# A change to a kernel

A Trainium2 kernel in Tile. Each change is traced through the code before it is run; then its result is given, and at the end why.

## The inputs

From the reference program:

~~~python
kernel_name = 'mk_conv_attn_hybrid_d4_conv_nchw128_5daa79'
~~~

The reference program's inputs, by name, type and shape:

~~~text
x: float32 [4, 128, 48, 48]
L0_conv_ln1_g: float32 [128]
L0_conv_ln1_b: float32 [128]
L0_conv_in_proj_w: float32 [512, 128]
L0_conv_conv_w: float32 [256, 1, 3, 3]
L0_conv_conv_b: float32 [256]
L0_conv_x_proj_w: float32 [4, 40, 256]
L0_conv_dt_w: float32 [4, 256, 8]
L0_conv_dt_b: float32 [4, 256]
L0_conv_A_logs: float32 [4, 256, 16]
L0_conv_Ds: float32 [4, 256]
L0_conv_outn_g: float32 [256]
L0_conv_outn_b: float32 [256]
L0_conv_out_proj_w: float32 [128, 256]
L1_conv_w_off: float32 [27, 128, 3, 3]
L1_conv_b_off: float32 [27]
L1_conv_weight: float32 [128, 128, 3, 3]
L1_conv_gamma: float32 [128]
L1_conv_beta: float32 [128]
L1_conv_run_mean: float32 [128]
L1_conv_run_var: float32 [128]
L2_attn_tok_W: float32 [128, 128]
L2_attn_tok_b: float32 [128]
L2_attn_ln1_g: float32 [8, 128]
L2_attn_ln1_b: float32 [8, 128]
L2_attn_Wq: float32 [8, 128, 128]
L2_attn_bq: float32 [8, 128]
L2_attn_Wk: float32 [8, 128, 128]
L2_attn_bk: float32 [8, 128]
L2_attn_Wv: float32 [8, 128, 128]
L2_attn_bv: float32 [8, 128]
L2_attn_Wo: float32 [8, 128, 128]
L2_attn_bo: float32 [8, 128]
L2_attn_ln2_g: float32 [8, 128]
L2_attn_ln2_b: float32 [8, 128]
L2_attn_W1: float32 [8, 128, 512]
L2_attn_b1: float32 [8, 512]
L2_attn_W2: float32 [8, 512, 128]
L2_attn_b2: float32 [8, 128]
L2_attn_proj: float32 [8, 44, 16]
L2_attn_enc_lin_W: float32 [128, 10]
L2_attn_enc_lin_b: float32 [10]
L2_attn_dec_lin_W: float32 [10, 128]
L2_attn_dec_lin_b: float32 [128]
L2_ffn_gate_w: float32 [64, 128]
L2_ffn_gate_b: float32 [64]
L2_ffn_weight1: float32 [64, 129, 512]
L2_ffn_weight2: float32 [64, 513, 128]
L3_attn_qkv_w: float32 [384, 128]
L3_attn_qkv_b: float32 [384]
L3_attn_out_w: float32 [128, 128]
L3_attn_out_b: float32 [128]
L3_ffn_gate_w: float32 [64, 128]
L3_ffn_gate_b: float32 [64]
L3_ffn_weight1: float32 [64, 129, 512]
L3_ffn_weight2: float32 [64, 513, 128]
~~~

## The kernel

This version passes the check below. Parts that the changes do not touch are left out, as marked.

~~~python
from contextlib import ExitStack
import numpy as np
import concourse.bass as bass
import concourse.tile as tile
from concourse import mybir
from concourse.masks import make_identity
F32 = mybir.dt.float32
I32 = mybir.dt.int32
AF = mybir.ActivationFunctionType
ALU = mybir.AluOpType
AX = mybir.AxisListType
PSUM = bass.MemoryType.PSUM
DRAM = bass.MemoryType.DRAM
P = 128
NB = 4
C = 128
HW = 48
L = HW * HW
NT = L // P
BLK = 384
NBLK = L // BLK
G3 = BLK // P
DI = 256
ND = DI // P
NS = 16
NR = 8
NK = 4
CH = 768
# ... lines 29 to 39 left out
FCH = -(-NH2 * NF // P)
VW = DH2 + 1
# ... lines 42 to 45 left out
TOPK = 8
# ... lines 47 to 49 left out
DH3 = C // NH3
NP3 = NH3 // 2
# ... lines 52 to 55 left out
class Env:
    def __init__(self, ctx, tc):
        self.tc, self.nc = tc, tc.nc
        nc = self.nc
        self.const = ctx.enter_context(tc.tile_pool(name="const", bufs=1))
        self.ident = self.const.tile([P, P], F32, name="ident")
# ... lines 62 to 75 left out
CT = 512
HBUF = 3
HB = BLK // 2
def _layer0(ctx, env, dr, io, table, offs):
    nc, tc, ident = env.nc, env.tc, env.ident
    cp = ctx.enter_context(tc.tile_pool(name="l0c", bufs=1))
    wp = ctx.enter_context(tc.tile_pool(name="l0w", bufs=1))
    sp = ctx.enter_context(tc.tile_pool(name="l0s", bufs=2))
# ... lines 84 to 86 left out
    py = ctx.enter_context(tc.tile_pool(name="l0y", bufs=1, space=PSUM))
# ... lines 88 to 113 left out
    one = cp.tile([P, 1], F32, name="one")
# ... lines 115 to 118 left out
    nc.vector.reduce_sum(dsum, Ds, axis=AX.X)
# ... lines 120 to 264 left out
    def prepare(x, before_it):
        k, at = x.k, x.at
# ... lines 267 to 281 left out
        def projected(s):
            nc.scalar.copy(t["xd"][:, bass.ts(s, BLK)], t.pop("pp"))
            if s == CH // BLK - 1:
                x.rows = dr.tile([NS, CH], F32, name="rows", bufs=2)
# ... lines 286 to 303 left out
        def parts(s, d):
# ... lines 305 to 330 left out
        def total(d, which):
# ... lines 332 to 375 left out
    def spread(x, n):
# ... lines 377 to 396 left out
    def times_b(x, n, engine):
        if engine is nc.gpsimd:
            h = sp.tile([P, ND, CH], F32, name="h", bufs=HBUF)
            x.__dict__.setdefault("h", {})[n] = h
            own = slice(x.ct, x.ct + CT)
            nc.gpsimd.tensor_mul(h[:, 1, own], x.du[:, 1, own], x.rB[n][:, own])
        elif engine is nc.vector:
            own = slice(x.cv, x.cv + CH - CT)
            b = x.rB.pop(n)[:, own].unsqueeze(1).to_broadcast([P, ND, CH - CT])
            nc.vector.tensor_mul(x.h[n][:, :, own], x.du[:, :, own], b)
# ... lines 407 to 416 left out
    def scan(x, n, d, part=None):
        h, da = x.h[n][:, d, :], x.dA[n, d]
        b, first = h, 0.0
        if x.before is not None:
            first = x.before.carry[:, d, n : n + 1]
        if part == 0:
            own = slice(x.ct, x.ct + CT)
            h, da, b = h[:, own], da[:, own], b0
        elif part == 1:
            own = slice(x.cv, x.cv + CH - CT)
            i = CT - 1 if x.k < 2 else CH - CT
            first = h[:, i : i + 1]
            h, da = h[:, own], da[:, own]
# ... lines 430 to 435 left out
    def keep(x, n):
        if x.ci < NCH - 1:
            end = CH - 1 if x.k < 2 else 0
            nc.gpsimd.tensor_copy(x.carry[:, :, n : n + 1], x.h[n][:, :, end : end + 1])
    def turn(x, n, q):
        tt = ps.tile([P, 2, DI], F32, name="ps", tag="ps")
        for m in range(2):
            for d in range(ND):
                nc.tensor.transpose(
                    tt[:, m, bass.ts(d, P)], x.h[n][:, d, bass.ts(2 * q + m, P)], ident
# ... lines 446 to 452 left out
    def back(x, n, q):
        for m in range(2):
            hs = x.hs.pop((n, q, m))
            for d in range(ND):
                nc.tensor.matmul(
                    yp[:, q, (2 * d + m) * P : (2 * d + m + 1) * P],
                    hs[:, bass.ts(d, P)],
                    ident,
# ... lines 461 to 466 left out
    def take(x, q):
        if q == 0:
            x.ys = sp.tile([P, ND, CH], F32, name="ys", bufs=1)
        nc.scalar.copy(
            x.ys[:, :, q * 2 * P : (q + 1) * 2 * P],
            yp[:, q, :].rearrange("p (d f) -> p d f", d=ND),
        )
    def collect(x, d):
# ... lines 475 to 480 left out
        else:
            dst = y[:, d, x.at : x.at + CH]
        if x.k == 0:
            nc.vector.scalar_tensor_tensor(
                dst,
                u_hw[:, d, x.at : x.at + CH],
# ... lines 487 to 495 left out
    def after(im, j):
# ... lines 497 to 510 left out
        def turn_y(g0, g1):
            t["pt"] = pt = psum(P, g1 - g0, DI)
            for g in range(g0, g1):
                for d in range(ND):
                    nc.tensor.transpose(
                        pt[:, g - g0, bass.ts(d, P)], t["yb"][:, d, bass.ts(g, P)], ident
                    )
        def turned(g0, g1):
            if g0 == 0:
                t["yt"] = sp.tile([P, G3, DI], F32, name="yt", bufs=1)
            nc.scalar.copy(t["yt"][:, g0:g1, :], t.pop("pt"))
            if g1 == G3:
                t["first"], t["second"] = standardise(t["yt"])
        def back_y(d):
            t["pt"] = pt = psum(P, BLK)
            for g in range(G3):
                nc.tensor.transpose(pt[:, bass.ts(g, P)], t["yt"][:, g, bass.ts(d, P)], ident)
        def normed(d):
# ... lines 529 to 534 left out
            nc.scalar.activation(
                t["yn"][:, d, :],
                t.pop("pt"),
# ... lines 538 to 550 left out
        def gate_out(d):
            if d == 0:
                t["z"] = sp.tile([P, ND, BLK], F32, name="yb" if banks else "yt", bufs=1)
            nc.scalar.copy(t["z"][:, d, :], t.pop("pz"))
# ... lines 555 to 565 left out
        def added():
            nc.vector.tensor_add(t["xb"], t["xb"], t.pop("po"))
            nc.gpsimd.tensor_copy(rows_of(pads[0], j), by_row(t["xb"]))
        def to_table():
            t["pt"] = pt = psum(P, G3, P)
            for g in range(G3):
                nc.tensor.transpose(pt[:, g, :], t["xb"][:, bass.ts(g, P)], ident)
        def out():
            xt = sp.tile([P, G3, C], F32, name="xt")
            nc.scalar.copy(xt, t.pop("pt"))
            nc.sync.dma_start(im.tok[cols, :].rearrange("(g p) c -> p g c", p=P), xt)
            if j == NBLK - 1:
# ... lines 578 to 606 left out
    def offsets(im, j):
        t = {}
        def own(*shape):
            return pu.tile(list(shape), F32, name="pu", tag="pu") if banks else psum(*shape)
        def third(i, n):
            if n == 0:
                t["pp"] = own(NOFF, HB)
            taps(t["pp"], woT, pads[0], 2 * j + i, 3 * n, 3 * n + 3)
        def rows(i):
# ... lines 616 to 622 left out
            nc.scalar.activation(
                t["fo"][:, bass.ts(i, HB)], t.pop("pp"), AF.Identity, bias=bo
            )
        def turn():
            t["pt"] = pt = own(P, G3, NOFF)
            for g in range(G3):
                nc.tensor.transpose(
                    pt[:, g, :], t["fo"][:, bass.ts(g, P)], ident[:NOFF, :NOFF]
                )
        def out():
            ft = sp.tile([P, G3, NOFF], F32, name="ft")
            nc.vector.tensor_copy(ft, t.pop("pt"))
            i0 = im.b * NT + j * G3
            nc.sync.dma_start(offs[:, i0 : i0 + G3, :], ft)
        return [
# ... lines 638 to 640 left out
            lambda: (rows(0), third(1, 0)),
            lambda: third(1, 1),
            lambda: third(1, 2),
            lambda: rows(1),
# ... lines 645 to 647 left out
    def post(im):
        if banks:
            lists = [f(im, j) for f in (after, offsets) for j in range(NBLK)]
            starts = [6 * j for j in range(NBLK)]
            starts += [9 * j + 23 for j in range(NBLK)]
            return merged(lists, starts)
        return merged([after(im, j) for j in range(NBLK)], 18) + chained(
            [offsets(im, j) for j in range(NBLK)]
        )
    images = [Image(b) for b in range(NB)]
    pieces = [Piece(images[b], *p) for b in range(NB) for p in PIECES]
# ... lines 659 to 663 left out
    class Lane:
        def __init__(self, items, places):
            self.items, self.places, self.at, self.done = items, places, 0, 0
        def go(self):
            self.at += 1
            while self.done * self.places < len(self.items) * min(self.at, self.places):
                self.items[self.done]()
                self.done += 1
    with tc.manual_schedule(engines=ORDERED):
        free = [(pf, "pf"), (ps, "ps"), (ps, "ps")]
        banks += free
        for s in pre(images[0]):
# ... lines 676 to 681 left out
        for g in range(2):
            do(spread, g)
# ... lines 684 to 692 left out
        for g in range(len(pieces) * NS + 2):
# ... lines 694 to 697 left out
            if (p, n) == (0, 5) and b < NB:
                if b:
                    items = post(images[b - 1])
# ... lines 701 to 707 left out
            if (p, n) == (5, 0) and b + 1 < NB:
                lanes["image"] = Lane(pre(images[b + 1]), 3 * 6 * NS)
# ... lines 710 to 715 left out
            do(spread, g + 2)
# ... lines 717 to 721 left out
            if ended:
                take(ended, 2)
            do(turn, g - 1, 2)
            do(back, g - 1, 0)
            if ending:
                take(ending, 0)
            fill()
            do(back, g - 1, 1)
            if ending:
                take(ending, 1)
# ... lines 732 to 742 left out
        for s in post(images[-1]):
            s()
def layer1(env, io, table, offs, T):
    with ExitStack() as ctx:
        _layer1(ctx, env, io, table, offs, T)
def _layer1(ctx, env, io, table, offs, T):
    nc, tc, ident = env.nc, env.tc, env.ident
    cp = ctx.enter_context(tc.tile_pool(name="l1c", bufs=1))
    sp = ctx.enter_context(tc.tile_pool(name="l1s", bufs=2))
    ps = ctx.enter_context(tc.tile_pool(name="l1p", bufs=3, space=PSUM))
    po = ctx.enter_context(tc.tile_pool(name="l1o", bufs=2, space=PSUM))
# ... lines 754 to 757 left out
    def row(name):
        t = cp.tile([P, C], F32, name=name)
        nc.scalar.dma_start(t, io[name].to_broadcast([P, C]))
# ... lines 761 to 770 left out
    for b in range(NB):
# ... lines 772 to 804 left out
        for i in range(NT):
            sT = sp.tile([P, TAPS, P], F32, name="sT")
            for t0 in range(0, TAPS, 3):
                pt = ps.tile([P, 3, P], F32, name="pt")
                for t in range(t0, t0 + 3):
                    g = sp.tile([P, 4 * C], F32, name="g", bufs=8)
                    j = i * TAPS + t
                    nc.gpsimd.indirect_dma_start(
# ... lines 813 to 815 left out
                        in_offset=bass.IndirectOffsetOnAxis(ap=idx[:, j : j + 1], axis=0),
                    )
                    gw = sp.tile([P, 4, C], F32, name="gw", bufs=4)
                    nc.vector.tensor_mul(
                        gw,
                        g.rearrange("p (q c) -> p q c", c=C),
                        wq[:, i, t, :].unsqueeze(2).to_broadcast([P, 4, C]),
                    )
                    for q in range(4):
                        nc.tensor.matmul(
                            pt[:, t - t0, :], gw[:, q, :], ident, start=q == 0, stop=q == 3
# ... lines 827 to 832 left out
            nc.scalar.activation(T[:, b * NT + i, :], out, AF.Relu)
def normed_T(env, sp, ps, src, mean, rstd, i0, out, scale=1.0, bias=None):
# ... lines 835 to 847 left out
    for g in range(G3):
        nc.tensor.transpose(pt[:, bass.ts(g, P)], xn[:, g, :], env.ident)
    if bias is None:
# ... lines 851 to 853 left out
def layer2(env, io, T):
    with ExitStack() as ctx:
        _layer2(ctx, env, io, T)
NBL = NB * NBLK
# ... lines 858 to 862 left out
def _layer2(ctx, env, io, T):
    nc, tc, ident, ones = env.nc, env.tc, env.ident, env.ones_row
    cp = ctx.enter_context(tc.tile_pool(name="l2c", bufs=1))
    wp = ctx.enter_context(tc.tile_pool(name="l2w", bufs=2))
    bp = ctx.enter_context(tc.tile_pool(name="l2b", bufs=3))
    sp = ctx.enter_context(tc.tile_pool(name="l2s", bufs=2))
    dr = ctx.enter_context(tc.tile_pool(name="l2d", bufs=1, space=DRAM))
    ps = ctx.enter_context(tc.tile_pool(name="l2p", bufs=7, space=PSUM))
    pcp = ctx.enter_context(tc.tile_pool(name="l2pc", bufs=1, space=PSUM))
# ... lines 872 to 878 left out
    cos = load("l2_cos", [P, L])
    sin = load("l2_sin", [P, L])
    sq_sum = load("l2_sqsum", [P, NH2])
    own = load("l2_own", [P, FCH, NH2, VW])
# ... lines 883 to 887 left out
    nc.sync.dma_start(dec_b[:, 0, :], io["l2_dec_b"].to_broadcast([P, C]))
    tok_w = load("l2_tok_w", [P, C])
    tok_b = cp.tile([P, 1, C], F32, name="tok_b")
    nc.sync.dma_start(tok_b[:, 0, :], io["l2_tok_b"].to_broadcast([P, C]))
# ... lines 892 to 898 left out
    h = T
    kept = dr.tile([P, NB * NT, C], F32, name="kept")
    def chunk(c):
        return slice(c * P, min((c + 1) * P, NF * NH2))
    def at(b, j):
        return slice(b * NT + j * G3, b * NT + (j + 1) * G3)
# ... lines 905 to 933 left out
    def transposed(xn, pt):
        for g in range(G3):
            nc.tensor.transpose(pt[:, bass.ts(g, P)], xn[:, g, :], ident)
    pe = bp.tile([P, NT, C], F32, name="dk")
    nc.scalar.dma_start(pe, io["l2_pe"])
    nc.gpsimd.tensor_add(pe, pe, tok_b.to_broadcast([P, NT, C]))
    st1 = []
    for b in range(NB):
        first = stats()
        for j in range(NBLK):
            nc.sync.dma_start(kept[:, at(b, j), :], h[:, at(b, j), :])
# ... lines 945 to 947 left out
        for j in range(NBLK):
# ... lines 949 to 955 left out
            nc.vector.tensor_add(h[:, at(b, j), :], pp, pe[:, j * G3 : (j + 1) * G3, :])
            measure(st1[b], b, j)
        finish(st1[b], 0, NT)
    def weights(i):
# ... lines 960 to 967 left out
        w["rows"] = weight("rows", [1, 2, C])
        w["col"] = lambda c: cols[:, i, c : c + 1]
        return w
    def prepare(w):
# ... lines 972 to 977 left out
        rows = w["rows"]
        pb = psum(1, C)
        nc.tensor.matmul(pb, w["col"](BV), w["wo"], start=True, stop=True)
        nc.vector.tensor_add(rows[:, 0, :], rows[:, 0, :], pb)
        pb = psum(P, 2, C)
        nc.tensor.matmul(pb, ones, rows.rearrange("p r c -> p (r c)"), start=True, stop=True)
        w["bias"] = wp.tile([P, 2, C], F32, name="bias")
        nc.scalar.copy(w["bias"], pb)
    def biased(w, r, b, j):
        hb = h[:, at(b, j), :]
        nc.gpsimd.tensor_add(hb, hb, w["bias"][:, r : r + 1, :].to_broadcast([P, G3, C]))
    def rotated(w, name, b0, b1, xT, j):
        a = bass.ts(j, BLK)
        pa, pb = psum(P, BLK), psum(P, BLK)
        nc.tensor.matmul(pa, w[name], xT, start=True, stop=True)
        nc.tensor.matmul(pb, w[name + "r"], xT, start=True, stop=True)
# ... lines 994 to 996 left out
        nc.vector.scalar_tensor_tensor(q, pa, b0, cos[:, a], op0=ALU.add, op1=ALU.mult)
        nc.scalar.activation(sq, pa, AF.Square, bias=b0)
        nc.vector.scalar_tensor_tensor(r, pb, b1, sin[:, a], op0=ALU.add, op1=ALU.mult)
        nc.gpsimd.tensor_add(q, q, r)
        return q, sq
    class Layer:
        def __init__(self, i, first):
# ... lines 1004 to 1006 left out
            self.second = [stats() for b in range(NB)]
            self.after = [stats() for b in range(NB)]
            self.image = [{} for b in range(NB)]
            self.block = {}
    def block(y, n):
        b, j = divmod(n, NBLK)
# ... lines 1013 to 1017 left out
    def k1(y, n):
        t, s, b, j = block(y, n)
        col = y.w["col"]
        if j % (NBLK // 2) == 0:
            s.setdefault("dk", []).append(bp.tile([P, NT // 2, NH2 * NF], F32, name="dk"))
            s.setdefault("v", []).append(bp.tile([P, NT // 2, NH2, VW], F32, name="v"))
        if j == 0:
            s["kmax"] = sp.tile([P, NT, NH2], F32, name="kmax")
            s["xs"] = sp.tile([P, NBLK], F32, name="xs")
# ... lines 1027 to 1041 left out
    def k3(y, n):
        t, s, b, j = block(y, n)
        t0 = j * G3 % (NT // 2)
        dk, v = s["dk"][2 * j // NBLK], s["v"][2 * j // NBLK]
# ... lines 1046 to 1054 left out
        for g in range(G3):
# ... lines 1056 to 1059 left out
            nc.vector.reduce_max(
                s["kmax"][:, i, :], pd.rearrange("p (h m) -> p h m", m=NF), axis=AX.X
            )
        for g in range(G3):
            nc.vector.tensor_mul(
                vt[:, g, :, :DH2],
                pv[:, g, :C].rearrange("p (h d) -> p h d", d=DH2),
                vt[:, g, :, DH2:].to_broadcast([P, NH2, DH2]),
            )
    def largest_keys(s):
        km = sp.tile([P, NH2], F32, name="km")
        top = sp.tile([NH2, 1], F32, name="top")
        wide = sp.tile([NH2, NH2], F32, name="wide")
        s["kall"] = sp.tile([P, NH2], F32, name="kall")
        def tokens():
            nc.vector.reduce_max(km, s["kmax"].rearrange("p t h -> p h t"), axis=AX.X)
            xs = sp.tile([P, 1], F32, name="xs1")
            nc.vector.reduce_sum(xs, s["xs"], axis=AX.X)
# ... lines 1078 to 1081 left out
        def partitions():
            pt = psum(NH2, P)
            nc.tensor.transpose(pt, km, ident)
            nc.vector.reduce_max(top, pt, axis=AX.X)
            nc.vector.tensor_scalar(
                wide, ident[:NH2, :NH2], top, -1.0, op0=ALU.mult, op1=ALU.mult
            )
        def spread():
            pt = psum(P, NH2)
            nc.tensor.matmul(pt, ones8, wide, start=True, stop=True)
# ... lines 1092 to 1094 left out
        return [wait, wait, partitions, spread]
# ... lines 1096 to 1099 left out
    def context(y, s, c):
# ... lines 1101 to 1114 left out
        nc.vector.tensor_mul(s["kv"][:n, c, :], out, own[:n, c].rearrange("p h d -> p (h d)"))
    def q0(y, n):
        t, s, b, j = block(y, n)
        col = y.w["col"]
        t["q"], t["qsq"] = rotated(y.w, "wq", col(BQ), col(BQS), t.pop("xT"), j)
    def q1(y, n):
        t, s, b, j = block(y, n)
        for g in range(G3):
# ... lines 1123 to 1127 left out
            mx = sp.tile([P, NH2], F32, name="mx", bufs=4)
            nc.vector.reduce_max(mx, dd, axis=AX.X)
            nc.vector.tensor_add(mx, mx, pd[:, NH2 * NF :])
            e = e_bufs[g][:, : NH2 * NF]
            nc.vector.tensor_sub(
                e.rearrange("p (h m) -> p h m", m=NF),
                dd,
                mx.unsqueeze(2).to_broadcast([P, NH2, NF]),
            )
            nc.scalar.activation(e, e, AF.Exp)
    def q2(y, n):
        t, s, b, j = block(y, n)
        t["eT"] = []
        for g in range(G3):
            pt = psum(P, FCH, P)
            for c in range(FCH):
                nc.tensor.transpose(pt[:, c, :], e_bufs[g][:, bass.ts(c, P)], ident)
# ... lines 1145 to 1147 left out
    def q3(y, n):
# ... lines 1149 to 1164 left out
        nc.vector.tensor_mul(
            t["o"].rearrange("p g (h d) -> p (g h) d", d=DH2),
            pnv[:, :, :DH2],
            rd.to_broadcast([P, G3 * NH2, DH2]),
# ... lines 1169 to 1175 left out
    def q5(y, n):
# ... lines 1177 to 1182 left out
        nc.vector.tensor_add(h[:, at(b, j), :], h[:, at(b, j), :], pp)
# ... lines 1184 to 1205 left out
    def f3(y, n):
# ... lines 1207 to 1217 left out
        nc.vector.tensor_add(h[:, at(b, j), :], h[:, at(b, j), :], pp)
# ... lines 1219 to 1224 left out
    def m0(y, n):
# ... lines 1226 to 1229 left out
        transposed(h[:, at(b, j), :], pt)
# ... lines 1231 to 1240 left out
    def m2(y, n):
# ... lines 1242 to 1247 left out
        nc.vector.tensor_add(h[:, at(b, j), :], pp, dec_b.to_broadcast([P, G3, C]))
# ... lines 1249 to 1261 left out
    def whole(y, n):
        if n % NBLK == NBLK - 1:
            s = y.image[n // NBLK]
# ... lines 1265 to 1267 left out
    def some(count):
        for _ in range(count):
            if pieces:
                pieces.pop(0)()
# ... lines 1272 to 1304 left out
    for b in range(NB):
        for j in range(NBLK):
            t = sp.tile([P, G3, C], F32, name="r")
            nc.sync.dma_start(t, kept[:, at(b, j), :])
            th = sp.tile([P, G3, C], F32, name="eT", bufs=G3)
            nc.scalar.activation(th, h[:, at(b, j), :], AF.Tanh)
            nc.vector.tensor_add(T[:, at(b, j), :], t, th)
def experts(env, io, pre, T, out=None):
    with ExitStack() as ctx:
        _experts(ctx, env, io, pre, T, out)
def _experts(ctx, env, io, pre, T, final):
    nc, tc, ident = env.nc, env.tc, env.ident
    cp = ctx.enter_context(tc.tile_pool(name=pre + "c", bufs=1))
    wp = ctx.enter_context(tc.tile_pool(name=pre + "w", bufs=4))
    sp = ctx.enter_context(tc.tile_pool(name=pre + "s", bufs=2))
    ps = ctx.enter_context(tc.tile_pool(name=pre + "p", bufs=8, space=PSUM))
    w1_io, w2_io = io[pre + "w1"], io[pre + "w2"]
    npair = NB // 2
# ... lines 1323 to 1333 left out
    xh = cp.tile([P, NB * NT, C], F32, name="xh")
    G = cp.tile([P, npair, L], F32, name="G")
    pooled = cp.tile([P, NE, QC], F32, name="pooled")
    nc.gpsimd.memset(pooled, 0.0)
    oT = cp.tile([P, NB, NE], F32, name="oT")
    image = [{} for b in range(NB)]
    def measure(b):
        t = image[b]
        def tiles(i0):
            if i0 == 0:
                t["st"] = sp.tile([P, NT, nc.vector.BN_STATS_DIM], F32, name="st")
                t["mv"] = sp.tile([P, NT, nc.vector.BN_AGGR_DIM], F32, name="mv", bufs=NB)
                t["rstd"] = sp.tile([P, NT], F32, name="rstd", bufs=NB)
                t["shift"] = sp.tile([P, NT], F32, name="shift", bufs=NB)
            for i in range(i0, i0 + G3):
                nc.vector.bn_stats(out=t["st"][:, i, :], in_=T[:, b * NT + i, :])
# ... lines 1350 to 1358 left out
    def gates(q):
        t = {}
        def norm(j):
            for r in range(2):
                b = 2 * q + r
                m = image[b]
                for g in range(G3):
                    i = j * G3 + g
                    src, dst = T[:, b * NT + i, :], xh[:, b * NT + i, :]
# ... lines 1368 to 1380 left out
        def turn(j):
            t[j] = []
            for r in range(2):
                pt = psum(P, BLK)
                for g in range(G3):
                    i = (2 * q + r) * NT + j * G3 + g
                    nc.tensor.transpose(pt[:, bass.ts(g, P)], xh[:, i, :], ident)
# ... lines 1388 to 1393 left out
        def project(j):
            pg = psum(P, BLK)
            for r, xT in enumerate(t.pop(j)):
# ... lines 1397 to 1400 left out
        def step(j):
            if j + 1 < NBLK:
                norm(j + 1)
            if 0 <= j < NBLK:
# ... lines 1405 to 1407 left out
        return [lambda j=j: step(j) for j in range(-1, NBLK + 1)]
    def select(q):
        p = G[:, q, :]
        t = {}
        def largest():
            t["top"] = sp.tile([P, TOPK], F32, name="top")
            nc.vector.max(out=t["top"], in_=p)
            t["mx"] = sp.tile([P, 1], F32, name="mx")
            nc.vector.tensor_scalar_mul(t["mx"], t["top"][:, :1], -1.0)
        def exps():
            t["total"] = sp.tile([P, 1], F32, name="total")
            nc.scalar.activation(t["top"], t["top"], AF.Exp, bias=t["mx"])
            nc.scalar.activation(p, p, AF.Exp, bias=t["mx"], accum_out=t["total"])
        def rest():
            nc.vector.reciprocal(t["total"], t["total"])
            t["rest"] = sp.tile([P, L], F32, name="rest", bufs=1)
            nc.vector.match_replace(
                out=t["rest"], in_to_replace=t["top"], in_values=p, imm_value=0.0
            )
            t["GT"] = sp.tile([P, NT, P], F32, name="GT", bufs=1)
        def keep(j):
            a = bass.ts(j // 2, 2 * BLK)
            if j % 2 == 0:
                nc.vector.tensor_sub(p[:, a], p[:, a], t["rest"][:, a])
                nc.vector.tensor_scalar_mul(p[:, a], p[:, a], t["total"])
            pt = psum(P, G3, P)
            for g in range(G3):
                nc.tensor.transpose(pt[:, g, :], p[:, bass.ts(j * G3 + g, P)], ident)
# ... lines 1436 to 1448 left out
        return (
            [largest, exps, rest]
            + [lambda j=j: keep(j) for j in range(NBLK)]
            + [lambda r=r: pool(r) for r in range(2)]
        )
    class Group:
# ... lines 1455 to 1462 left out
        def own(self, g):
            e = self.e0 + g
            return ident[:NE, e : e + 1].to_broadcast([NE, QC])
        def hidden(self):
# ... lines 1467 to 1475 left out
            for g in range(EG):
                nc.tensor.matmul(
                    ph[g * QC : (g + 1) * QC, :], self.own(g), b1, start=False, stop=True
# ... lines 1479 to 1481 left out
        def turned(self):
            pt = psum(P, NHC, P)
            for c in range(NHC):
                nc.tensor.transpose(pt[:, c, :], self.h[:, :, c], ident)
            self.hT = sp.tile([P, NHC, P], F32, name="hT")
            nc.vector.tensor_copy(self.hT, pt)
        def output(self):
# ... lines 1489 to 1498 left out
            for g in range(EG):
                nc.tensor.matmul(
                    po[g * QC : (g + 1) * QC, :], self.own(g), b2, start=False, stop=True
# ... lines 1502 to 1504 left out
        def keep(self):
            pt = psum(P, EG, QC)
            nc.tensor.transpose(pt.rearrange("p g t -> p (g t)"), self.o4, ident)
            nc.vector.tensor_copy(
                oT[:, :, self.e0 : self.e0 + EG].rearrange("p b e -> p e b"), pt[:, :, :NB]
            )
    def turn_T(tT, n):
        pt = psum(P, BLK)
        for g in range(G3):
            nc.tensor.transpose(pt[:, bass.ts(g, P)], T[:, n * G3 + g, :], ident)
# ... lines 1515 to 1525 left out
    with tc.manual_schedule(engines=ORDERED):
# ... lines 1527 to 1531 left out
        if final is not None:
            tT = cp.tile([P, NB * L], F32, name="tT", tag="xh")
        last, turns = None, 0
        for n in range(NE // EG + 1):
# ... lines 1536 to 1544 left out
            while tT is not None and turns * (NE // EG) < NB * NBLK * n:
# ... lines 1546 to 1548 left out
        for q in range(npair):
            pt = psum(P, C)
            both_oT = oT[:, 2 * q : 2 * q + 2, :].rearrange("p b e -> p (b e)")
            nc.tensor.transpose(pt, both_oT, ident)
            o = sp.tile([P, C], F32, name="o")
            nc.scalar.copy(o, pt)
            halves = [slice(r * NE, (r + 1) * NE) for r in range(2)]
            for j in range(NBLK):
                pp = [psum(P, BLK) for r in range(2)]
                if final is None:
# ... lines 1559 to 1565 left out
                                stop=True,
                            )
                    for r in range(2):
                        i0 = (2 * q + r) * NT + j * G3
                        dst = T[:, i0 : i0 + G3, :].rearrange("p g c -> p (g c)")
                        nc.vector.tensor_add(dst, dst, pp[r])
                    continue
                for r, half in enumerate(halves):
                    nc.tensor.matmul(
                        pp[r], o[half, :], G[half, q, bass.ts(j, BLK)], start=True, stop=True
                    )
                for r in range(2):
                    b = 2 * q + r
                    res = sp.tile([P, BLK], F32, name="res", tag=f"xT{r}")
                    nc.vector.tensor_add(res, tT[:, bass.ts(b * NBLK + j, BLK)], pp[r])
                    nc.sync.dma_start(final[b][:, bass.ts(j, BLK)], res)
# ... lines 1582 to 1587 stand in the diff
    cp = ctx.enter_context(tc.tile_pool(name="l3c", bufs=1))
    bp = ctx.enter_context(tc.tile_pool(name="l3b", bufs=2))
    sp = ctx.enter_context(tc.tile_pool(name="l3s", bufs=2))
    ps = ctx.enter_context(tc.tile_pool(name="l3p", bufs=1, space=PSUM))
    pa = ctx.enter_context(tc.tile_pool(name="l3a", bufs=1, space=PSUM))
    pb = ctx.enter_context(tc.tile_pool(name="l3x", bufs=2, space=PSUM))
    po = ctx.enter_context(tc.tile_pool(name="l3o", bufs=1, space=PSUM))
    def load(name, shape):
        t = cp.tile(shape, F32, name=name)
        nc.sync.dma_start(t, io[name])
        return t
    def psum(*shape):
        return ps.tile(list(shape), F32, name="ps", tag="ps")
    w_qk = load("l3_wqk", [P, 2, NP3, P])
    b_qk = load("l3_bqk", [P, 2, NP3])
    w_v = load("l3_wv", [P, C])
    v_b = load("l3_v_b", [P, 1])
    oT_w = load("l3_owT", [P, C])
    o_b = load("l3_ob", [1, C])
    bias = cp.tile([P, 1, C], F32, name="bias")
    later = load("l3_later", [P, P])
    spread = [cp.tile([P, G3, P], F32, name=f"spread{i}") for i in range(NP3)]
    values = [cp.tile([P, NT, NH3, 2 * DH3], F32, name=f"v{i}") for i in range(2)]
    class Image:
        def __init__(self, b):
            self.b = b
            self.T = T[:, b * NT : (b + 1) * NT, :]
            self.v = values[b % 2]
    def normed(im):
        t = {}
        def some(g0):
            if g0 == 0:
# ... lines 1620 to 1622 left out
                im.q = bp.tile([P, NP3, L], F32, name="q")
                im.k = bp.tile([P, NP3, L], F32, name="k")
            for g in range(g0, g0 + G3):
                nc.vector.bn_stats(out=t["st"][:, g, :], in_=im.T[:, g, :])
# ... lines 1627 to 1631 left out
    def prepare(im, j):
        at = bass.ts(j, BLK)
        t = {}
        def norm():
            t["xn"] = sp.tile([P, G3, C], F32, name="xn")
            for g in range(G3):
                i = j * G3 + g
                nc.vector.tensor_scalar(
                    t["xn"][:, g, :],
                    im.T[:, i, :],
# ... lines 1642 to 1646 left out
        def turn():
            own = im.T[:, j * G3 : (j + 1) * G3, :]
            nc.gpsimd.tensor_add(own, own, bias.to_broadcast([P, G3, C]))
            pt = psum(P, BLK)
            for g in range(G3):
                nc.tensor.transpose(pt[:, bass.ts(g, P)], t["xn"][:, g, :], ident)
            t["xT"] = sp.tile([P, BLK], F32, name="xT")
            nc.scalar.copy(t["xT"], pt)
        def project(s, p):
            pq = psum(P, BLK)
            nc.tensor.matmul(pq, w_qk[:, s, p, :], t["xT"], start=True, stop=True)
            if s:
                nc.scalar.activation(
                    im.k[:, p, at], pq, AF.Identity, bias=b_qk[:, s, p : p + 1]
                )
            else:
                nc.vector.tensor_scalar(
                    im.q[:, p, at],
                    pq,
                    b_qk[:, s, p : p + 1],
                    DH3**-0.5,
                    op0=ALU.add,
                    op1=ALU.mult,
                )
        def value():
            pv = psum(P, G3, C)
            for g in range(G3):
                nc.tensor.matmul(
                    pv[:, g, :], t["xT"][:, bass.ts(g, P)], w_v, start=True, stop=True
                )
            nc.scalar.copy(
                im.v[:, j * G3 : (j + 1) * G3, :, :DH3],
                pv.rearrange("p g (h d) -> p g h d", d=DH3),
            )
# ... lines 1681 to 1724 stand in the diff
            for g in range(G3):
                nc.tensor.matmul(pp[:, g, :], oT[:, bass.ts(g, P)], oT_w, start=True, stop=True)
            dst = im.T[:, j * G3 : (j + 1) * G3, :]
            nc.vector.tensor_add(dst, dst, pp)
        return project
    class Block:
        def __init__(self, im, j, p):
            self.im, self.j, self.p = im, j, p
            self.last = (j + 1) * G3 - 1
    def scores(x, t):
        g0 = max(t - x.j * G3, 0)
        cols = slice(g0 * P, BLK)
        sc = pb.tile([P, 2, 512], F32, name="scT")
        for r in range(2):
            rows = slice(r * 64, r * 64 + 64)
            nc.tensor.matmul(
                sc[:, r, cols],
                x.im.k[rows, x.p, bass.ts(t, P)],
                x.im.q[rows, x.p, x.j * BLK + g0 * P : (x.j + 1) * BLK],
# ... lines 1744 to 1747 left out
        nc.scalar.activation(pT[:, :, cols], sc[:, :, cols], AF.Exp)
        if t >= x.j * G3:
            own = pT[:, :, g0 * P : (g0 + 1) * P]
            nc.gpsimd.affine_select(
                out=own,
                in_=own,
# ... lines 1754 to 1760 left out
    def weighed(x, t):
        g0 = max(t - x.j * G3, 0)
        cols = slice(g0 * P, BLK)
        if t == 0:
            x.out = po.tile([P, BLK], F32, name="out")
        pT = x.pT.pop(t)
# ... lines 1767 to 1774 left out
        if t == x.last:
# ... lines 1776 to 1779 left out
            for r in range(2):
                for i in range(2):
                    ch, at = (2 * x.p + r) * DH3, r * 64 + i * DH3
                    nc.sync.dma_start(
                        x.im.sums[i][ch : ch + DH3, :], raw[at : at + DH3, :]
# ... lines 1785 to 1801 left out
    for s in spread:
        nc.gpsimd.memset(s, 0.0)
    for v in values:
        nc.gpsimd.memset(v, 1.0)
    images = [Image(b) for b in range(NB)]
    blocks = [Block(im, j, p) for im in images for j in range(NBLK) for p in range(NP3)]
    def preparation(im):
        return normed(im) + [s for j in range(NBLK) for s in prepare(im, j)]
    def run(steps):
        for s in steps:
            s()
    with tc.manual_schedule(engines=ORDERED):
        pr = psum(1, C)
        nc.tensor.matmul(pr, v_b, oT_w, start=True, stop=True)
        nc.vector.tensor_add(o_b, o_b, pr)
        pr = psum(P, C)
# ... lines 1818 to 1824 stand in the diff
        for i, x in enumerate(blocks):
# ... lines 1826 to 1842 stand in the diff
                if others and (t % 2 == 0 or n < 7):
                    others.pop(0)()
                waiting.append((x, t))
                if len(waiting) > UNIT_LAG:
                    y, s = waiting.pop(0)
# ... lines 1848 to 1859 stand in the diff
                doing += divide(y)
        run(doing)
def program(tc, io, out):
    with ExitStack() as ctx:
        env = Env(ctx, tc)
        nc = tc.nc
        with ExitStack() as conv:
            dr = conv.enter_context(tc.tile_pool(name="dr", bufs=1, space=DRAM))
            table = dr.tile([NB * TROWS, 4 * C], F32, name="table")
            offs = dr.tile([P, NB * NT, NOFF], F32, name="offs")
            layer0(env, dr, io, table, offs)
            state = ctx.enter_context(tc.tile_pool(name="state", bufs=1))
            T = state.tile([P, NB * NT, C], F32, name="T")
            layer1(env, io, table, offs, T)
        layer2(env, io, T)
        experts(env, io, "f2_", T)
        layer3(env, io, T)
        experts(env, io, "f3_", T, out)
def positions(dim):
# ... lines 1879 to 1881 left out
    s = np.arange(L, dtype=np.float32)[:, None] * inv[None, :].astype(np.float32)
    return np.sin(s), np.cos(s)
def constants():
    n, c = np.arange(L), np.arange(C)
# ... lines 1886 to 1891 left out
    own = np.zeros((FCH * P, NH2, VW), np.float32)
    for h in range(NH2):
        own[h * NF : (h + 1) * NF, h] = 1.0
    eps = np.zeros((NH2, VW), np.float32)
    eps[:, DH2] = L * EPSF
    return {
        "l1_grid": grid.reshape(2, NT, P, TAPS).transpose(2, 0, 1, 3),
        "l2_sin": np.tile(np.repeat(sin, 2, axis=1), (1, NH2)).T * sign[:, None],
        "l2_cos": np.tile(np.repeat(cos, 2, axis=1), (1, NH2)).T,
        "l2_pe": np.concatenate(positions(C), axis=1).reshape(NT, P, C).transpose(1, 0, 2),
# ... lines 1902 to 1904 left out
        "l2_own": own.reshape(FCH, P, NH2, VW).transpose(1, 0, 2, 3),
        "l2_eps": eps.reshape(1, NH2 * VW),
        "l3_later": np.where(c[:, None] < c, np.float32(NEG), np.float32(0.0)),
    }
def layout(i):
    def chunks(a):
        a = a.reshape(a.shape[:-1] + (ND, P))
        return a.transpose((a.ndim - 1, a.ndim - 2) + tuple(range(a.ndim - 2)))
    def swapped(a):
        return a.reshape(a.shape[:-1] + (C // 2, 2))[..., ::-1].reshape(a.shape)
    l0 = {k[8:]: v for k, v in i.items() if k.startswith("L0_conv_")}
    l1 = {k[8:]: v for k, v in i.items() if k.startswith("L1_conv_")}
    l2 = {k[8:]: v for k, v in i.items() if k.startswith("L2_attn_")}
    l3 = {k[8:]: v for k, v in i.items() if k.startswith("L3_attn_")}
    perm = [*range(0, 2 * TAPS, 2), *range(1, 2 * TAPS, 2), *range(2 * TAPS, NOFF)]
    cols = [l2["ln1_g"], l2["ln1_b"], l2["bq"], swapped(l2["bq"]), l2["bk"], swapped(l2["bk"])]
    cols += [l2["bv"], l2["ln2_g"], l2["ln2_b"]]
    cols += [l2["b1"][:, f : f + P] for f in range(0, DFF, P)]
    proj = np.zeros((NL, C, NH2 * NF), np.float32)
# ... lines 1924 to 1934 stand in the diff
        "l0_ln_g": l0["ln1_g"][:, None],
        "l0_ln_b": l0["ln1_b"][:, None],
        "l0_ipT": l0["in_proj_w"].T,
        "l0_cw": l0["conv_w"].reshape(ND, P, TAPS).transpose(1, 0, 2),
        "l0_cb": chunks(l0["conv_b"]),
        "l0_xpT": chunks(l0["x_proj_w"]),
        "l0_dtT": l0["dt_w"].transpose(2, 0, 1),
        "l0_dtb": chunks(l0["dt_b"]),
        "l0_Al": l0["A_logs"].reshape(NK, ND, P, NS).transpose(2, 1, 0, 3),
        "l0_Ds": chunks(l0["Ds"]),
        "l0_og": chunks(l0["outn_g"]),
        "l0_ob": chunks(l0["outn_b"]),
        "l0_opT": l0["out_proj_w"].T.reshape(ND, P, C).transpose(1, 0, 2),
        "l1_woT": l1["w_off"].reshape(NOFF, C, TAPS)[perm].transpose(1, 2, 0),
        "l1_bo": l1["b_off"][perm][:, None],
        "l1_w": l1["weight"].reshape(C, C, TAPS).transpose(1, 2, 0),
# ... lines 1951 to 1964 left out
        "l2_w2": l2["W2"].reshape(NL, DFF // P, P, C).transpose(0, 2, 1, 3),
        "l3_wqk": w_qk,
        "l3_bqk": b_qk,
        "l3_wv": l3["qkv_w"][2 * C :].T,
        "l3_v_b": l3["qkv_b"][2 * C :, None],
        "l3_owT": l3["out_w"].T,
        "l3_ob": l3["out_b"][None],
# ... lines 1972 to 1976 left out
    for pre, name in (("f2_", "L2_ffn_"), ("f3_", "L3_ffn_")):
        o[pre + "gate_w"] = i[name + "gate_w"].T
# ... lines 1979 to 1982 left out
def kernel(**inputs):
# ... lines 1984 to 1992 left out
    out = nc.dram_tensor("out", (NB, C, L), F32, kind="ExternalOutput").ap()
# ... lines 1994 to 1996 left out
    return r.results[0]["out"].reshape(NB, C, HW, HW)
~~~

## The check

Each version is built for the chip and then run in the instruction-level simulator with its race detector on. The run must end, and the outputs must be finite and agree with the reference within bounds. A version can fail by a data race, a semaphore race, a deadlock, NaN or inf, wrong values, a read of memory that it has not written, or a refusal by the build. The simulator fills memory that was never written with NaN and refuses most reads of bytes that still belong to an earlier tile. Tile gives a tile its slot at its first write; tiles of one tag take their slots in the order in which the code first writes them, while other ready work may be reordered; a deadlock over slots is found when the kernel is built. The race detector takes semaphore waits and drains, with what follows from them, as order. Queue order serves between TensorE's matmuls and transposes, except in the row-tile case below; on another engine it does not order a compute instruction's write after an earlier compute instruction's read, whatever the distance. It also counts as data races, when nothing orders them, two engines on one PSUM bank and 32-partition quadrant, reads included; two matmuls from different row tiles of one tiling mode into one bank and quadrant; and two Pool instructions in which different Q7 cores both read or both write the same 16 partitions, the cores being counted from each operand's start partition. A wait on an engine's compute instruction covers its earlier compute instructions. Most reads of SBUF or PSUM bytes last written under another tensor's name are refused, padding included.

## Change 1, to the kernel above

~~~diff
--- before.py
+++ after.py
@@ -1582,6 +1582,7 @@
 def layer3(env, io, T):
     with ExitStack() as ctx:
         _layer3(ctx, env, io, T)
+KW = 256
 UNIT_LAG = 3
 def _layer3(ctx, env, io, T):
     nc, tc, ident = env.nc, env.tc, env.ident
@@ -1681,44 +1682,48 @@
         return [norm, turn] + [
             lambda s=s, p=p: project(s, p) for s in range(2) for p in range(NP3)
         ] + [value]
-    def largest(im, j, p):
-        neg = spread[p]
+    def largest(im, j):
         t = {}
         def part(i, s):
             n = (i + 1) * P
-            at, end = s * 512, min(s * 512 + 512, n)
+            at, end = s * KW, min(s * KW + KW, n)
             if s == 0:
-                t["mx"] = sp.tile([P, 2, 5], F32, name="mx")
-            sc = pa.tile([P, 2, 512], F32, name="sc")
-            for r in range(2):
-                rows = slice(r * 64, r * 64 + 64)
-                nc.tensor.matmul(
-                    sc[:, r, : end - at],
-                    im.q[rows, p, bass.ts(i, P)],
-                    im.k[rows, p, at:end],
-                    start=True,
-                    stop=True,
-                )
+                t["mx"] = sp.tile([P, 2, NP3, L // KW], F32, name="mx")
+            sc = pa.tile([P, 2, NP3, KW], F32, name="sc")
+            for p in range(NP3):
+                for r in range(2):
+                    r0 = r * 64 + p * DH3
+                    rows = slice(r0, r0 + DH3)
+                    nc.tensor.matmul(
+                        sc[:, r, p, : end - at],
+                        im.q[rows, p, bass.ts(i, P)],
+                        im.k[rows, p, at:end],
+                        start=True,
+                        stop=True,
+                    )
             if end == n:
-                own = sc[:, :, n - P - at : n - at]
-                nc.vector.tensor_add(own, own, later.unsqueeze(1).to_broadcast([P, 2, P]))
-            nc.vector.reduce_max(t["mx"][:, :, s], sc[:, :, : end - at], axis=AX.X)
+                own = sc[:, :, :, n - P - at : n - at]
+                mask = later.unsqueeze(1).unsqueeze(1).to_broadcast([P, 2, NP3, P])
+                nc.vector.tensor_add(own, own, mask)
+            nc.vector.reduce_max(t["mx"][:, :, :, s], sc[:, :, :, : end - at], axis=AX.X)
             if end == n:
-                top = sp.tile([P, 2], F32, name="top")
-                nc.vector.reduce_max(top, t["mx"][:, :, : s + 1], axis=AX.X)
-                nc.vector.tensor_scalar_mul(neg[:, i - j * G3, DH3 :: 2 * DH3], top, -1.0)
-        def take():
+                top = sp.tile([P, 2, NP3], F32, name="top")
+                nc.vector.reduce_max(top, t["mx"][:, :, :, : s + 1], axis=AX.X)
+                for p in range(NP3):
+                    neg = spread[p][:, i - j * G3, (1 - p) * DH3 :: 2 * DH3]
+                    nc.vector.tensor_scalar_mul(neg, top[:, :, p], -1.0)
+        def take(p):
             pm = psum(P, BLK)
             for g in range(G3):
-                nc.tensor.transpose(pm[:, bass.ts(g, P)], neg[:, g, :], ident)
+                nc.tensor.transpose(pm[:, bass.ts(g, P)], spread[p][:, g, :], ident)
             at = bass.ts(j, BLK)
             nc.vector.tensor_add(im.q[:, p, at], im.q[:, p, at], pm)
         parts = [
             lambda i=i, s=s: part(i, s)
             for i in range(j * G3, (j + 1) * G3)
-            for s in range(-(-(i + 1) * P // 512))
+            for s in range(-(-(i + 1) * P // KW))
         ]
-        return parts, take
+        return parts, lambda: [take(p) for p in range(NP3)]
     def output(im, j, oT):
         def project():
             pp = psum(P, G3, C)
@@ -1818,7 +1823,7 @@
         nc.tensor.matmul(pr, env.ones_row, o_b, start=True, stop=True)
         nc.scalar.copy(bias[:, 0, :], pr)
         run(normed(images[0]) + prepare(images[0], 0))
-        parts, take = largest(images[0], 0, 0)
+        parts, take = largest(images[0], 0)
         run(parts + [take])
         others = [s for j in range(1, NBLK) for s in prepare(images[0], j)]
         waiting, done, doing = [], [], []
@@ -1826,17 +1831,19 @@
             n = x.last + 1
             if x.j == 0 and x.p == 0 and x.im.b + 1 < NB:
                 others += preparation(images[x.im.b + 1])
-            following = blocks[i + 1] if i + 1 < len(blocks) else None
-            parts, take = largest(following.im, following.j, following.p) if following else ([], None)
-            if following and following.im is x.im and x.im.b == 0:
-                need = (NBLK - 1 - following.j) * (2 + 2 * NP3 + 1)
-                need += 0 if x.im.b + 1 == NB else len(preparation(images[1]))
-                while len(others) > need:
-                    others.pop(0)()
-            total = len(parts)
+            following = blocks[i + NP3] if i + NP3 < len(blocks) else None
+            if x.p == 0:
+                parts, take = largest(following.im, following.j) if following else ([], None)
+                total, units = len(parts), 0
+                if following and following.im is x.im and x.im.b == 0:
+                    need = (NBLK - 1 - following.j) * (2 + 2 * NP3 + 1)
+                    need += 0 if x.im.b + 1 == NB else len(preparation(images[1]))
+                    while len(others) > need:
+                        others.pop(0)()
             for t in range(n):
                 scores(x, t)
-                while parts and (total - len(parts)) * max(n - 1, 1) < total * (t + 1):
+                units += 1
+                while parts and (total - len(parts)) * (NP3 * n - 1) < total * units:
                     parts.pop(0)()
                 if doing:
                     doing.pop(0)()
@@ -1848,12 +1855,13 @@
                     weighed(y, s)
                     if s == y.last and y.p == NP3 - 1:
                         doing += divide(y)
-            run(parts)
-            if following and following.im is not x.im:
-                run(others)
-                others = []
-            if take:
-                take()
+            if x.p == NP3 - 1:
+                run(parts)
+                if following and following.im is not x.im:
+                    run(others)
+                    others = []
+                if take:
+                    take()
         for y, s in waiting:
             weighed(y, s)
             if s == y.last and y.p == NP3 - 1:
@@ -1924,11 +1932,14 @@
     for h in range(NH2):
         proj[:, h * DH2 : (h + 1) * DH2, h * NF : (h + 1) * NF] = l2["proj"].transpose(0, 2, 1)
     w_qk = np.zeros((C, 2, NP3, 2, 2, DH3), np.float32)
-    w_qk[:, :, :, :, 0] = l3["qkv_w"][: 2 * C].T.reshape(C, 2, NP3, 2, DH3)
+    wide = l3["qkv_w"][: 2 * C].T.reshape(C, 2, NP3, 2, DH3)
+    for p in range(NP3):
+        w_qk[:, :, p, :, p] = wide[:, :, p]
     w_qk = w_qk.reshape(C, 2, NP3, P)
     b_qk = np.zeros((2, NP3, 2, 2, DH3), np.float32)
-    b_qk[:, :, :, 0] = l3["qkv_b"][: 2 * C].reshape(2, NP3, 2, DH3)
-    b_qk[1, :, :, 1, 0] = 1.0
+    for p in range(NP3):
+        b_qk[:, p, :, p] = l3["qkv_b"][: 2 * C].reshape(2, NP3, 2, DH3)[:, p]
+        b_qk[1, p, :, 1 - p, 0] = 1.0
     b_qk = b_qk.reshape(2, NP3, P).transpose(2, 0, 1)
     o = {
         "x": i["x"].reshape(NB, C, L),
~~~

### Trace

1. The hunks in order.
- `KW = 256`: new key width per part.
- `largest(im, j)`: one call covers every p. `mx` becomes [P, 2, NP3, L // KW], `sc` in pool `pa` (PSUM, bufs=1) becomes [P, 2, NP3, KW], `top` becomes [P, 2, NP3]. The matmuls contract over DH3 rows from `r0 = r * 64 + p * DH3`. The write into `spread[p]` starts at column `(1 - p) * DH3`. `take` runs over all p.
- Opening call: `largest(images[0], 0)`.
- Block loop: `following` is `blocks[i + NP3]`, and the parts are made at `x.p == 0` and paced over `NP3 * n` units.
- Loop end: `run(parts)`, `run(others)` and `take()` run only at `x.p == NP3 - 1`.
- Host layout: head data of pair p goes to slot p of each 64-row half, and the constant 1.0 in k goes to slot 1 - p.

2. Constants. NH3 stands in lines left out. `w_qk` of shape (C, 2, NP3, 2, 2, DH3) is reshaped to (C, 2, NP3, P), so 4 * DH3 = 128. That gives DH3 = 32, NH3 = 4, NP3 = 2. L = 2304, NT = 18, NBLK = 6, G3 = 3, and L // KW = 9.

3. Space and index range. `sc` was 2 * 512 * 4 = 4096 bytes per partition and is now 2 * 2 * 256 * 4 = 4096, the same two banks. The last part has i = 17, n = 2304, nine values of s (0..8), which fit the 9 slots of `mx`. At s = 8, at = 2048 and end = 2304. `mx` grows from 40 to 144 bytes.

4. Layout of `sc`. The offset of (r, p) is r * 2048 + p * 1024 bytes. With a bank-aligned tile, r = 0 is bank A and r = 1 is bank B. In each bank p = 0 takes the first 256 columns and p = 1 the second 256. Each output is at most 256 columns and stays inside one bank.

5. The four matmuls of `part(0, 0)`, where n = 128, at = 0, end = 128, in issue order:
- p = 0, r = 0: rows 0..31, bank A, bytes 0..511.
- p = 0, r = 1: rows 64..95, bank B, bytes 0..511.
- p = 1, r = 0: rows 32..63, bank A, bytes 1024..1535.
- p = 1, r = 1: rows 96..127, bank B, bytes 1024..1535.

The stationary operand `im.q[rows, p, bass.ts(i, P)]` is [32, 128], so every output covers partitions 0..127, all four quadrants. Both operands start at the same partition, 0, 64, 32 or 96. The Trainium skill, in "TensorE: Matmul & The Clock Gate", gives 0/32/64/96 as tile positions taken from the operands' start partitions, so all four operands are legal. Each is a different row tile of the 32-row mode.

6. Are the first and third matmuls ordered? They come from row tiles 0 and 32 and both write bank A on the same quadrants. The Trainium skill, in "PSUM — Partial Sum Buffer", states that different row tiles cannot access one bank at the same time and that software must synchronise them. It adds that disjoint columns do not avoid a collision. The check says queue order does not serve across row tiles. Tile gives two TensorE instructions queue order only, and both outputs lie in the one tile `sc`. Between them stands only the second matmul. The third reads `im.q[32:64, 1, ...]` and `im.k[32:64, 1, ...]`, written by `project(0, 1)` on VectorE and `project(1, 1)` on ScalarE. Those writes follow projection matmuls issued earlier, so a wait on them does not follow from the first `sc` matmul. The add and `reduce_max` come after all four matmuls. No wait or drain separates the pair, and the second and fourth (tiles 64 and 96, bank B) are in the same position. In the old code each row tile (rows 0..63 and rows 64..127) had its own bank through `sc[:, r, ...]`. This is a PSUM bank race, present in every part and first in the opening `run(parts + [take])`.

7. Does `start=True` on the p = 1 matmul damage the p = 0 result? It clears the written-bits of the bank and leaves the data. Every matmul here is `start=True, stop=True` and nothing accumulates afterwards, so the values stand.

8. Mask and reductions. For i = 0: `own` is columns 0..127. For i = 1: n = 256, columns 128..255. For i = 2, s = 1: at = 256, end = 384, columns 0..127. For i = 17, s = 8: columns 128..255. All lie inside `: end - at`, which the four matmuls wrote. `mask` is an SBUF broadcast with three free dims, and the add has a single PSUM input with an fp32 output. `mx[..., : s + 1]` is read after s = 0..s of the same i are written, since the parts list keeps s ascending.

9. Layout against `spread`. For p = 0 the slice `32 :: 64` gives columns 32 and 96. For p = 1 the slice `0 :: 64` gives columns 0 and 64. After the transpose these are q rows r * 64 + (1 - p) * 32. `b_qk[1, p, :, 1 - p, 0] = 1.0` puts the ones of k on those same rows, where `w_qk` is zero. The data rows r * 64 + p * 32 match `r0`. `scores` contracts `slice(r * 64, r * 64 + 64)` and so sees data plus shift. The remaining columns of `spread` hold the zeros from `nc.gpsimd.memset(s, 0.0)`. The arithmetic agrees.

10. Order of the loop. At i = 0 (j = 0, p = 0), `following` is blocks[2], j = 1, and need = 4 * 7 plus the preparation of image 1. `others` holds 35 plus that preparation, so the 7 steps of `prepare(images[0], 1)` run before the parts. `take` follows at i = 1, before the scores of block j = 1 at i = 2. At j = 5 of image 0, `following` is image 1, j = 0. Its parts (4, paced over 36 units) start at the first unit and need `prepare` of image 1, j = 0. The while loop at j = 4 (need = 0 plus that preparation) and the per-unit pops govern this. The length of `normed` depends on lines left out, so the count is not closed here. The last two blocks have `following` None: `parts` is empty and `take` is None, both set at p = 0.

11. Weighing. Step 6 holds on every schedule, comes from printed lines, and is met in the first part of layer 3. The open count in step 10 would matter only five block pairs later. Space, operand legality and values close in steps 3, 5 and 7 to 9. The forecast is that the build succeeds and the race detector stops the run at the third matmul into `sc`, two row tiles in one bank and quadrant.

Verdict before the run: it fails with a data race (chance of passing: 5 in 100).

### Result

The version failed with a data race.

~~~text
PsumBankConflict: PSUM bank conflict (core 0): PE WRITE(sc_101014) and the earlier PE WRITE(sc_101014) both use PSUM bank 1, partitions 0-31, and nothing orders them: the earlier instruction is PE instruction #43307 and engine PE is only synchronized with PE instructions through #43303. PSUM collision: two Tensor Engine matmuls from different row tiles (stationary operands at SBUF partitions 0 and 32, tiling mode 32x128) write the same PSUM bank quadrant (partitions 0-127 and 0-127) without ordering. The PE array runs different row tiles of one tiling mode concurrently; on trn2 this is NRT error 1004 (PSUM_COLLISION) at 4 or more fp32 columns per matmul and silently wrong sums at 1-2 columns.
Prior Instruction I-101015 :  PE Matmult out=[dt.float32@sc_101014_set:[[1024, 128], [1, 128]]] in=[dt.float32@k_100946_set:[[4608, 32], [1, 128]], dt.float32@q_100945_set:[[4608, 32], [1, 128]]] start_tensor_calc=True stop_tensor_calc=True tile_size=(32, 128) tile_position=(0, 0) 
Current Instruction I-101017 :  PE Matmult out=[dt.float32@sc_101014_set+256:[[1024, 128], [1, 128]]] in=[dt.float32@k_100946_set+149760:[[4608, 32], [1, 128]], dt.float32@q_100945_set+149760:[[4608, 32], [1, 128]]] start_tensor_calc=True stop_tensor_calc=True tile_size=(32, 128) tile_position=(32, 0) 
~~~

## Trying a fix

Step 6 found this fault. The message's I-101015 and I-101017 are its first and third matmuls, at row tiles 0 and 32, both in PSUM bank 1; PE is synchronized only through #43303, before #43307. Each bank of `sc` must receive from one row tile only, which 64-row operands per `r` supply.

~~~diff
--- before.py
+++ after.py
@@ -1693,6 +1693,5 @@
             for p in range(NP3):
                 for r in range(2):
-                    r0 = r * 64 + p * DH3
-                    rows = slice(r0, r0 + DH3)
+                    rows = slice(r * 64, r * 64 + 64)
                     nc.tensor.matmul(
                         sc[:, r, p, : end - at],
~~~

Both matmuls of one `r` now share a row tile and bank, so queue order serves; the two tiles use different banks. The extra 32 rows add zero, since q's shift rows stay zero until `take`. Joint parts, `KW` and the slot layout remain, without four 32-row tiles. PSUM size is unchanged. Preparation of the next image has about 56 pops before block 5, likely enough despite left-out lines. A hidden later fault is the remaining risk. Chance of passing: 88 in 100.

The patched version passed the check.

The run confirms that one row tile per bank of `sc` removes the conflict; the patched version was not run on a chip. The patch cures the fault but gives up the 32-row contraction and its four row tiles. "must receive from one row tile only" is too strong, as a wait would also serve. "about 56 pops" leaves out that image 0's own preparation steps go first; the try's "likely" there rests on left-out lines.

## Why change 1 failed

The rule comes from the message and from the Trainium skill, "PSUM — Partial Sum Buffer": different row tiles may not use one bank at once, and software must order them. Before the change each row tile had its own bank through `sc[:, r, : end - at]`. A chip would likely be harmed too (not run): that page reports error 1004 from 4 fp32 columns, and these matmuls write 128.

The trace in hindsight. Step 6 decided it, built on the offsets of step 4 and the list in step 5. The message confirms the 32-row tile derived in step 2 without NH3 and the shared bank assumed in step 4. Step 10 rested on left-out lines of `normed` and stayed open; the patched version keeps that loop and its parts, and its simulator run met no fault there. The values of steps 7 and 9 were not reached in the failing run; the patched version keeps the layout of step 9 and passed, with the 64-row contraction in place of the 32-row one.

To carry over. When a change narrows a matmul's contraction rows or packs more outputs into one PSUM tile, compute the bank and the 32-partition quadrants of each output slice and the start partition of its operands. Matmuls from different row tiles of one tiling mode that write the same quadrant need separate banks, or a wait or an explicit drain between them.
